# A change to a kernel

A Trainium2 kernel in raw Bass. Each change is traced through the code before it is run; then its result is given, and at the end why.

## The inputs

From the reference program:

~~~python
kernel_name = 'mk_recurrent_d1_jaxref_r8_7c90e2'
_drawn_inputs = setup_inputs
def setup_inputs(seed: int=0):
    np.random.seed(seed)
    _w = jnp.asarray
    def _L0_attn_setup():
        import jax, jax.numpy as jnp
        import numpy as np
        D_MODEL = 256
        NUM_HEADS = 16
        HEAD_DIM = D_MODEL // NUM_HEADS
        SCALE = HEAD_DIM ** (-0.5)
        ALPHA = 1.0
        key = jax.random.key(seed)
        ks = jax.random.split(key, 9)
        B, T = (2, 256)
        s = 0.02
        w = lambda k: jax.random.normal(k, (D_MODEL, D_MODEL), jnp.float32) * s
        b = lambda k: jax.random.normal(k, (D_MODEL,), jnp.float32) * s
        return {'x': jax.random.normal(ks[0], (B, T, D_MODEL), jnp.float32), 'q_w': w(ks[1]), 'q_b': b(ks[2]), 'k_w': w(ks[3]), 'k_b': b(ks[4]), 'v_w': w(ks[5]), 'v_b': b(ks[6]), 'o_w': w(ks[7]), 'o_b': b(ks[8])}
    _L0_attn_in = _L0_attn_setup()
    def _L0_ffn_setup():
        import jax, jax.numpy as jnp
        import numpy as np
        NUM_EXPERTS = 8
        HIDDEN = 256
        INTER = 256
        TOP_K = 2
        key = jax.random.key(seed)
        ks = jax.random.split(key, 7)
        hidden_states = jax.random.normal(ks[0], (4, 256, HIDDEN), dtype=jnp.float32)
        gate_w = jax.random.normal(ks[1], (HIDDEN, NUM_EXPERTS), dtype=jnp.float32) * 0.02
        fc1_w = jax.random.normal(ks[2], (NUM_EXPERTS, HIDDEN, INTER), dtype=jnp.float32) * 0.02
        fc1_b = jnp.zeros((NUM_EXPERTS, INTER), dtype=jnp.float32)
        fc2_w = jax.random.normal(ks[3], (NUM_EXPERTS, INTER, HIDDEN), dtype=jnp.float32) * 0.02
        fc2_b = jnp.zeros((NUM_EXPERTS, HIDDEN), dtype=jnp.float32)
        alpha = jax.random.normal(ks[4], (NUM_EXPERTS,), dtype=jnp.float32)
        return {'hidden_states': hidden_states, 'gate_w': gate_w, 'fc1_w': fc1_w, 'fc1_b': fc1_b, 'fc2_w': fc2_w, 'fc2_b': fc2_b, 'alpha': alpha}
    _L0_ffn_in = _L0_ffn_setup()
    _d = {'L0_attn_x': _L0_attn_in['x'], 'L0_attn_q_w': _L0_attn_in['q_w'], 'L0_attn_q_b': _L0_attn_in['q_b'], 'L0_attn_k_w': _L0_attn_in['k_w'], 'L0_attn_k_b': _L0_attn_in['k_b'], 'L0_attn_v_w': _L0_attn_in['v_w'], 'L0_attn_v_b': _L0_attn_in['v_b'], 'L0_attn_o_w': _L0_attn_in['o_w'], 'L0_attn_o_b': _L0_attn_in['o_b'], 'L0_ffn_gate_w': _L0_ffn_in['gate_w'], 'L0_ffn_fc1_w': _L0_ffn_in['fc1_w'], 'L0_ffn_fc1_b': _L0_ffn_in['fc1_b'], 'L0_ffn_fc2_w': _L0_ffn_in['fc2_w'], 'L0_ffn_fc2_b': _L0_ffn_in['fc2_b'], 'L0_ffn_alpha': _L0_ffn_in['alpha']}
    _x0 = _d['L0_attn_x']
    _d['L0_attn_x'] = jax.random.normal(jax.random.fold_in(jax.random.key(seed), 1), (4, 1024, 256), dtype=_x0.dtype)
    del _x0
    return _d
def setup_inputs(seed=0):
    import zlib
    import numpy as np
    out = dict(_drawn_inputs(seed))
    spreads = {'L0_ffn_fc1_b': (0.0, 0.8), 'L0_ffn_fc2_b': (0.0, 0.8)}
    factors = {'L0_attn_q_w': 8.0,
     'L0_attn_q_b': 8.0,
     'L0_attn_k_w': 8.0,
     'L0_attn_k_b': 8.0,
     'L0_attn_v_w': 8.0,
     'L0_attn_v_b': 8.0,
     'L0_attn_o_w': 8.0,
     'L0_attn_o_b': 8.0,
     'L0_ffn_gate_w': 8.0,
     'L0_ffn_fc1_w': 8.0,
     'L0_ffn_fc2_w': 8.0,
     'L0_ffn_alpha': 8.0}
    for name, (base, spread) in spreads.items():
        noise = np.random.default_rng([zlib.crc32(name.encode()), seed]).standard_normal(out[name].shape)
        drawn = base * np.exp(spread * noise) if base else spread * noise
        out[name] = jnp.asarray(drawn.astype(out[name].dtype))
    for name, factor in factors.items():
        out[name] = (out[name] * factor).astype(out[name].dtype)
    return out
~~~

## The kernel

This version passes the check below. Parts that the changes do not touch are left out, as marked.

~~~python
import concourse.bass as bass
from concourse import mybir
from contextlib import ExitStack
fp32 = mybir.dt.float32
bf16 = mybir.dt.bfloat16
i32 = mybir.dt.int32
ALU = mybir.AluOpType
ACT = mybir.ActivationFunctionType
AX = mybir.AxisListType
P = 128
B, T, D = 4, 1024, 256
W = D + 1
H, HD = 16, 16
E = 8
KT = D // P
TB = T // P
NT = B * TB
HQ = 4
NQ = B * H // HQ
# ... lines 20 to 22 left out
NEG = -3.0e38
BANK = 512
# ... lines 25 to 32 left out
for ib in range(TB):
    width = P * (ib + 1)
    if width > BANK:
        PIECES += [(ib, 0, h, 1, BANK) for h in range(HQ)]
        width -= BANK
    PIECES += [(ib, P * (ib + 1) - width, h, BANK // width, width) for h in range(0, HQ, BANK // width)]
NP = len(PIECES)
TYPES = [[[(0, h, 0)] for h in range(HQ)]]
for jb in range(1, TB // 2):
    TYPES.append([[(jb, h, 0), (TB - jb, h, T - P * jb)] for h in range(HQ)])
TYPES.append([[(TB // 2, h, 0), (TB // 2, h + 1, T // 2)] for h in range(0, HQ, 2)])
NTY = len(TYPES)
UNITS = [(k, n, parts) for k, units in enumerate(TYPES) for n, parts in enumerate(units)]
NU = 2 * len(UNITS)
LAST_OF_TYPE = [2 * sum(len(u) for u in TYPES[:k + 1]) for k in range(NTY)]
SLOT = {(k, u): HQ * (k % 2) + ((u + 2) % HQ if k == 0 else u) for k, u, _ in UNITS}
NSLOT = 2 * HQ
# ... lines 50 to 56 left out
PIECE_BANKS = SCORE_BANKS = 3
assert len(BATCH_AFTER) == len(ITEMS_BEFORE_BATCH) == NTY and len(ITEMS_AFTER) == NU
# ... lines 59 to 68 left out
def stream(ahead, more=2):
    items = [("piece", ahead, i) for i in range(AHEAD if ahead else 0, NP)]
    items += [("piece", ahead + 1, i) for i in range(AHEAD_OF_MAXIMA)] + [("maxima", ahead, 0)]
    items += [("piece", ahead + 1, i) for i in range(AHEAD_OF_MAXIMA, AHEAD)]
    return [item for item in items if item[1] <= more]
PRO = len(stream(0))
SKIP = 16
WIN = len(stream(1))
assert WIN % PIECE_BANKS == 0 and NU % SCORE_BANKS == 0 and WIN == sum(ITEMS_AFTER)
AUG = 3
ROUNDS = 4
FIRST_TAIL = 1 + AUG * ROUNDS
LAST_ITEM = PRO + 1 + WIN * (NQ - 2) + len(stream(1, more=1))
MOVE_FROM = 2
PADS_FROM = MOVE_FROM + 1
# ... lines 84 to 100 stand in the diff
assert CHUNKS * CT == TB
PLAIN = 1
HALF = CT // 2
WARMING = 16
FIRST_BANK = (6, 3)
ZERO_TILES = E
KEY_WEIGHTS = ("wk", "kb")
WEIGHTS = ("wq", "qb", "wv", "gate")
CONSTS = ("idb", "mask", "maskT")
LATE_CONSTS = ("num", "before", "alpha", "wo", "ob", "vb")
NCONST = len(CONSTS) + len(LATE_CONSTS) + 2 * AUG
DEEP = 4
DEEP_Y = 8
# ... lines 114 to 135 stand in the diff
    items = stream(1, more=NQ - 1 - q)
    return items[:COUNTS_AT] + [("counts", 0, 0)] + items[COUNTS_AT:] if q == 0 else items
def items_at(i, n):
    steps = 8 * CHUNKS * (B - PLAIN)
    at = 8 * i + n
    count = lambda k: max(0, -(-(k - SKIP) * PRO // (steps - SKIP)))
    return count(at + 1) - count(at)
def is_last(q):
    return isinstance(q, int) and q == NQ - 1
def in_turn(ahead, what):
    for m in range(AHEAD_OF_PRODUCT):
        ahead(m)
    for m in range(NT // 2):
        what(m)
        if m + AHEAD_OF_PRODUCT < NT // 2:
            ahead(m + AHEAD_OF_PRODUCT)
def attention_moe_kernel(nc, x, wqT, wkT, wvT, woT, qb, kb, vb, ob, gate, w1, b1, w2, b2, alpha,
# ... lines 153 to 156 left out
    with ctx:
# ... lines 158 to 161 left out
        k_parts = nc.dram_tensor("k_parts", [NSPLIT, NQ * QF, T], bf16).ap()
        q_parts = nc.dram_tensor("q_parts", [NSPLIT, NQ * QF, T], bf16).ap()
        xn_dram = nc.dram_tensor("xn_dram", [B * T, D], fp32).ap()
        a_dram = nc.dram_tensor("a_dram", [B * D, T], fp32).ap()
        sum_dram = nc.dram_tensor("sum_dram", [NQ * HQ, T], fp32).ap()
        inv_dram = nc.dram_tensor("inv_dram", [NQ * HQ, T], fp32).ap()
        xs_dram = nc.dram_tensor("xs_dram", [(SLOTS + E) * P, W], fp32).ap()
# ... lines 169 to 182 left out
        w1_sb = sb("w1_sb", [P, E * KT, D])
# ... lines 184 to 190 left out
        v_all = sb("v_all", [P, NQ, TB, QF])
# ... lines 192 to 194 left out
        tile_expert = sb("tile_expert", [P, SLOTS], i32)
        y_row_of = sb("y_row_of", [P, SLOTS], i32)
# ... lines 197 to 204 left out
        ARENA = 16 * 1024 + CH
        arena = sb("arena", [P, ARENA])
        at = [0]
        def cut(cols, dt=fp32):
            words = cols if dt == fp32 else cols // 2
            a = arena[:, at[0]:at[0] + words]
            at[0] += words
            assert at[0] <= ARENA
            return a if dt == fp32 else a.bitcast(dt)
        def cut_parts():
            return [cut(NSPLIT * BANK, bf16).rearrange("p (s t) -> p s t", s=NSPLIT) for _ in range(4)]
        parts = [cut_parts()]
        xnT = [cut(KT * BANK).rearrange("p (k t) -> p k t", k=KT) for _ in range(CHUNKS)]
        last_parts = at[0]
        parts += [cut_parts()]
        after_probs = at[0]
        xb = [cut(CT * D).rearrange("p (t d) -> p t d", d=D) for _ in range(CHUNKS)]
        xnb = [cut(CT * D).rearrange("p (t d) -> p t d", d=D) for _ in range(CHUNKS)]
        whole = [[cut(BANK) for _ in range(4)] for _ in range(CHUNKS)]
        at[0] = ARENA - 2 * E * D
        gat = [cut(NT * E).rearrange("p (t e) -> p t e", e=E) for _ in range(6)]
        counts = cut(2 * NT * E).rearrange("p (h t e) -> p h t e", h=2, e=E)
        ahead_in, of_tile = counts[:, 0, :, :], counts[:, 1, :, :]
        col = [cut(NT) for _ in range(8)]
        need = cut(E * NT).rearrange("p (e k) -> p e k", e=E)
        ahead = cut(E * E).rearrange("p (e f) -> p e f", e=E)
        full = cut(SLOTS * (E - 1)).rearrange("p (n e) -> p n e", e=E - 1)
        some = [cut(E) for _ in range(3)]
        pad_f, past = [cut(E) for _ in range(2)]
        expert_f = cut(SLOTS)
        picked_b = cut(NT * E, bf16).rearrange("p (t e) -> p t e", e=E)
        tiles, base, upto = some
        upto_tile = gat[5]
        slot_f = cut(NT * 2).rearrange("p (t k) -> p t k", k=2)
        at[0] = 0
        probs = [cut(T) for _ in range(NSLOT)]
        assert at[0] == after_probs and HQ * T <= last_parts
        oT = cut(T)
        ob_rows = oT[:, 0:D].bitcast(bf16).rearrange("p (h d) -> p h d", h=2)
        ob_rest = oT[:, D:2 * D]
        vb_wide = probs[NSLOT - 1][:, T - D:T]
        ob_parts = oT[:, 2 * D:2 * D + NSPLIT * D // 2].bitcast(bf16).rearrange("p (s d) -> p s d", s=NSPLIT)
        inverse = cut(KT * T).rearrange("p (k t) -> p k t", k=KT)
        x_move = cut(CH * W).rearrange("p (t d) -> p t d", d=W)
        assert at[0] <= ARENA - 2 * E * D
        at[0] = ARENA - 2 * E * D
        b1_sb = cut(E * D).rearrange("p (e n) -> p e n", e=E)
# ... lines 252 to 262 stand in the diff
        ya = cut_pairs(DEEP)
        assert at[0] <= NSLOT * T
        at[0] = NSLOT * T + T
        ya += cut_pairs(DEEP_Y - DEEP)
        assert at[0] <= ARENA
        at[0] = 0
        gsum = [cut(2 * D) for _ in range(DEEP)]
        so = [cut(2 * D) for _ in range(DEEP)]
        assert at[0] <= after_moe
        aug = sb("aug", [P, 2 * AUG, HQ, T], bf16)
        k_aug = [aug[:, n, :, :] for n in range(AUG)]
        q_aug = [aug[:, AUG + n, :, :] for n in range(AUG)]
# ... lines 275 to 277 left out
        v_q = [sb(f"v_q{n}", [P, TB, HQ, 2 * HD]) for n in range(AUG)]
        sums = sb("sums", [P, B, P])
        mxa = sb("mxa", [P, HQ, TB + TB // 2])
        mrest = sb("mrest", [P, HQ, TB])
        msplit = sb("msplit", [P, NSPLIT * TB * HQ], bf16)
        mT = sb("mT", [NSPLIT * TB * HQ, P], bf16)
# ... lines 284 to 290 left out
        def bank(n, k=1):
            return ps[:, n * BANK:(n + k) * BANK]
        def piece_bank(base, i):
            return bank(((base if isinstance(base, int) else PRO) + i) % PIECE_BANKS)
        def score_bank(q, i):
            return bank(i % 6) if is_last(q) else bank(PIECE_BANKS + i % SCORE_BANKS)
# ... lines 297 to 307 left out
        passed = sem("passed")
        gap_ready = sem("gap_ready"); gexp_ready = sem("gexp_ready")
        picked = sem("picked"); counts_out = sem("counts_out"); shares_ready = sem("shares_ready")
        route_step = sem("route_step"); summed = sem("summed"); bases_ready = sem("bases_ready"); routed = sem("routed")
# ... lines 312 to 314 left out
        moe_w_in = sem("moe_w_in")
        ones_set = sem("ones_set"); vq_ready = sem("vq_ready")
        aug_in = [sem(f"aug_in{n}") for n in range(AUG)]
        piece_done = sem("piece_done"); piece_used = sem("piece_used")
        m_split = sem("m_split"); mT_ready = sem("mT_ready"); m_in = sem("m_in")
        s_done = sem("s_done"); exp_done = sem("exp_done")
        pv_done = sem("pv_done"); o_out = sem("o_out")
        o_stored = sem("o_stored"); sums_in = sem("sums_in"); inverse_ready = sem("inverse_ready")
        inverse_out = sem("inverse_out"); inverse_in = sem("inverse_in"); a_normed = sem("a_normed")
        xg_in = [sem(f"xg_in{n}") for n in range(CH)]
        t1_done = sem("t1_done"); xgT_out = sem("xgT_out"); l1_done = sem("l1_done"); h_out = sem("h_out")
        g_done = sem("g_done"); w1_ready = sem("w1_ready"); l2_done = sem("l2_done")
        y_out = sem("y_out"); y_stored = [sem(f"y_stored{n}") for n in range(STEP)]
# ... lines 328 to 353 left out
        def _(sp):
            for c in range(CHUNKS):
                sp.sem_inc(parts_out[c], 16 * 4)
                sp.sem_inc(xn_out[c], 16)
            sp.sem_inc(o_stored, 16 * 2 * HQ)
            def load_x_chunk(b, c):
                sp.dma_start(xb[c], x_t[:, bass.ds(TB * b + CT * c, CT), :]).then_inc(x_in[c], 16)
# ... lines 361 to 363 left out
            sp.sem_inc(x_in[0], 16)
# ... lines 365 to 377 left out
            def store_normalised(i, b, c):
                sp.wait_ge(xn_ready, i + 1)
                sp.wait_ge(xn_half, 1)
                sp.dma_start(xn_t[:, bass.ds(TB * b + CT * c, CT), :], xnb[c]).then_inc(xn_out[c], 16)
# ... lines 382 to 424 left out
            def store_head(q, h):
                sp.wait_ge(o_out, q + 2)
                row = 2 * HD * h
                sp.dma_start(a_dram[bass.ds(QF * q + HD * h, HD), :], oT[row:row + HD, :]).then_inc(o_stored, 16)
# ... lines 429 to 436 left out
            def load_sums(lo, hi):
                sp.wait_ge(o_stored, 16 * 2 * HQ * (HQ * hi + 1))
# ... lines 439 to 442 left out
            def load_inverses(n, b, first, count):
                sp.wait_ge(inverse_out, 16 * n + 16)
                if b > 0:
                    sp.wait_ge(a_normed, b)
                per = P // HD
                for g in range(first, first + count):
                    row = inv_dram[KT * per * b + g:KT * per * b + g + 1, :]
                    sp.dma_start(inverse[HD * g:HD * (g + 1), :, :],
                                 bass.AP(row.tensor, row.offset, [[0, HD], [per * T, KT], [1, T]])
                                 ).then_inc(inverse_in, 16)
# ... lines 453 to 462 left out
            def window(q, n, also=lambda: None):
                if q + 2 < NQ:
                    for g in range(2 * len(K_PART)):
                        sp.wait_ge(s_done, NU * q + 1 + PACE * g // 2)
                        load_rows(q + 2, (n + 2) % AUG, g)
# ... lines 468 to 470 left out
                if q + 1 < NQ:
                    load_maxima(q + 1, (n + 1) % AUG)
            window(0, 0)
            per = E // ROUNDS
            for q in range(1, FIRST_TAIL):
                window(q, q % AUG)
                t, r = (q - 1) // AUG, (q - 1) % AUG
                if r < per:
                    e = per * t + r
                    for dst, src in ((w1_sb, w1), (w2_sb, w2)):
                        sp.dma_start(dst[:, e * KT:(e + 1) * KT, :],
                                     src[e, :, :].rearrange("(k p) n -> p k n", p=P)).then_inc(moe_w_in, 16)
                else:
                    sp.wait_ge(routed, 1)
                    sp.wait_ge(pads_ready, 1)
                    for dst, src in ((b1_sb, b1), (b2_sb, b2)):
                        sp.dma_start(dst[:, per * t:per * (t + 1), :],
                                     src[:, per * t:per * (t + 1), :]).then_inc(moe_w_in, 16)
            load_sums(0, B - 1)
            for q in range(FIRST_TAIL, NQ - 1):
                window(q, q % AUG)
            sp.wait_ge(scattered, 16 * 2 * NT)
            sp.wait_ge(xs_zero, 32 + 16 * E)
            def load_tile(n, j):
                sp.wait_ge(t1_done, n + 1)
                if n >= CH:
                    sp.wait_ge(row_taken, n - CH + 1)
                sp.dma_start(x_move[:, j, :], xs_dram[bass.ts(n, P), :]).then_inc(xg_in[j], 16)
            for j in range(CH):
                load_tile(j, j)
            window(NQ - 1, (NQ - 1) % AUG)
            store_inverses(0, 0, B - 1)
            sp.wait_ge(vq_ready, HQ * (B - 1) + 1)
            load_a(0)
            load_inverses(0, 0, 0, P // HD)
            load_a(1)
            load_a(2)
            def load_x_pair(m):
                sp.dma_start(x_all[:, bass.ts(m, 2), :], x_t[:, bass.ts(m, 2), :]).then_inc(x_all_in, 16)
            pairs = iter(range(NT // 2))
            for n in range(CH, SLOTS):
                load_tile(n, n % CH)
                if n in range(5, 9):
                    load_inverses(0, 1, 2 * (n - 5), 2)
                elif n in range(9, 13):
                    store_head(NQ - 1, n - 9)
                elif n == 14:
                    load_sums(B - 1, B)
                elif n == 15:
# ... lines 520 to 527 stand in the diff
                    if n == X_PAIRS_BESIDE[0]:
                        sp.wait_ge(s_done, NU * NQ + 1)
                    load_x_pair(next(pairs))
            def load_y(m, j):
                sp.dma_start(ya[j].rearrange("p t k d -> p t (k d)"), y_t[:, 2 * m:2 * m + 2, :]).then_inc(ya_in[j], 16)
            for j in range(STEP):
                sp.wait_ge(y_stored[j], 16 * len(range(j, SLOTS, STEP)))
# ... lines 535 to 546 left out
        def _(pool):
            pool.sem_inc(split_done, 8)
            nc.gpsimd.memset(zeros, 0.0).then_inc(zeros_set, 1)
            for n in range(AUG):
# ... lines 551 to 557 left out
            with pool.Fori(0, B) as b:
# ... lines 559 to 564 left out
            def next_v(q, n):
                pool.wait_ge(pv_done, NTY * q + 3)
                take_v(q + 1, (n + 1) % AUG)
# ... lines 568 to 576 left out
            pool.dma_start(xs_t[:, SLOTS - ZERO_TILES:SLOTS, 1:W], many_zeros(ZERO_TILES)).then_inc(xs_zero, 16)
            pool.dma_start(xs_t[:, SLOTS - ZERO_TILES:SLOTS, 0:1], spare[:, :, 0:1].bitcast(fp32),
# ... lines 579 to 600 left out
            pool.sem_inc(summed, 1)
# ... lines 602 to 615 left out
            pool.sem_inc(routed, 1)
            next_v(1, 1)
            def clear_pads(e, q):
# ... lines 619 to 623 left out
                nc.gpsimd.indirect_dma_start(
                    out=xs_dram, in_=blank[:, 0:W], in_offset=None,
                    out_offset=bass.IndirectOffsetOnAxis(ap=pad_slot[:, e:e + 1], axis=0)).then_inc(xs_zero, 16)
# ... lines 627 to 662 left out
            for n in range(SLOTS):
# ... lines 664 to 667 left out
                nc.gpsimd.indirect_dma_start(
                    out=y_dram, in_=ysb[n % STEP], in_offset=None,
                    out_offset=bass.IndirectOffsetOnAxis(ap=y_row_of[:, n:n + 1], axis=0)).then_inc(y_stored[n % STEP], 16)
        @block.scalar
        def _(act):
            act.sem_inc(proj_out, 2)
            act.sem_inc(exp_done, SCORE_BANKS)
            act.sem_inc(o_out, 1)
            act.sem_inc(xgT_out, 2)
# ... lines 677 to 679 left out
            def take_transposed(i, c, k):
                act.wait_ge(xpose_done, 2 * i + k + 3)
                nc.scalar.activation(xnT[c][:, k, :], bank(6), ACT.Copy).then_inc(xT_ready, 1)
# ... lines 683 to 694 left out
            def take_values(i, b, c, t):
# ... lines 696 to 698 left out
                nc.scalar.activation(logits[:, TB * b + CT * c + t, :], bank(7)[:, D:D + E], ACT.Copy).then_inc(v_out, 1)
            def chunk(b, c, more):
                i = CHUNKS * b + c
                act.wait_ge(parts_out[c], 64 * b + 64)
                for n, (side, m) in enumerate(SIDES):
# ... lines 704 to 708 left out
                    elif i > 0:
# ... lines 710 to 731 left out
            def evacuate(q):
                act.wait_ge(o_stored, 16 * 2 * HQ * (q + 1))
                act.wait_ge(pv_done, NTY * q + NTY + 3)
                nc.scalar.activation(oT, bank(6, 2), ACT.Copy).then_inc(o_out, 1)
            def window(q, first=False):
                for i in range(NU):
# ... lines 738 to 741 left out
                    if k == 0 and i == 0:
                        act.wait_ge(pv_done, NTY * q + 1)
                    elif k == 0 and SLOT[k, u] == 0 and i % 2 == 0:
                        act.wait_ge(pv_done, NTY * q + 3)
                    elif k > 1 and u == 0 and i % 2 == 0:
                        act.wait_ge(pv_done, NTY * q + k + 2)
                    act.wait_ge(s_done, NU * q + i + 2)
                    nc.scalar.activation(probs[SLOT[k, u]][:, half], score_bank(q, i), ACT.Exp).then_inc(exp_done, 1)
                    if i == EVACUATE and 0 < q < NQ - 1:
# ... lines 751 to 755 left out
            for q in range(1, NQ):
                window(q)
            nc.scalar.activation(std[:, :], veps[:, :], ACT.Gelu)
            def x_evacuate(n, j):
                act.wait_ge(t1_done, n + 1 + CH)
                nc.scalar.activation(xgT[j % CH], bank(j % 2)[:, 0:D], ACT.Copy).then_inc(xgT_out, 1)
            def gelu(n, j):
                act.wait_ge(h_out, n + 3)
# ... lines 764 to 776 stand in the diff
                act.wait_ge(ya_in[m % DEEP_Y], 16 * (m // DEEP_Y) + 16)
                if m >= DEEP:
                    act.wait_ge(sg_done, m - DEEP + 1)
                for i in range(2):
                    ins = nc.scalar.activation(gsum[j][:, i * D:(i + 1) * D], ya[m % DEEP_Y][:, i, 0, :], ACT.Identity,
                                               scale=weight[:, 2 * m + i, 0:1])
# ... lines 783 to 788 left out
        def _(dve):
            dve.sem_inc(piece_used, PIECE_BANKS)
            dve.sem_inc(h_out, 2)
            dve.sem_inc(y_out, 2)
            def statistics(i, b, c):
                dve.wait_ge(x_in[c], 16 * b + 16)
                if not isinstance(i, int) or i >= CHUNKS:
# ... lines 796 to 802 left out
                dve.sem_inc(passed, 1)
# ... lines 804 to 814 left out
            def rest(i, c, n):
# ... lines 816 to 818 left out
                nc.vector.scalar_tensor_tensor(whole[c][n], bank(4 + n % 2), (kbs_sb, qb_sb)[side][:, m:m + 1],
# ... lines 820 to 830 left out
            mparts = [msplit[:, s * TB * HQ:(s + 1) * TB * HQ].rearrange("p (h t) -> p h t", t=TB)
                      for s in range(NSPLIT)]
            def reduce_piece(s, banks, piece):
# ... lines 834 to 837 left out
                if masked_by_vector(piece):
                    if lo > 0:
                        low = HQ + h // heads - (h + heads - 1)
                        dve.wait_ge(piece_used, s - low + PIECE_BANKS + 1)
                    for head in range(heads):
                        row = banks[:, head * width:(head + 1) * width]
                        begin = mxa[:, h + head, TB // 2 + ib:TB // 2 + ib + 1] if lo > 0 else NEG
# ... lines 845 to 847 left out
                    ins.then_inc(piece_used, 1)
                else:
                    nc.vector.tensor_reduce(mxa[:, h:h + heads, col_], src, AX.X, ALU.max).then_inc(piece_used, 1)
            def split_maxima(q, s):
                dve.wait_ge(piece_used, s + PIECE_BANKS + 1)
# ... lines 853 to 859 left out
            def take_maxima(q, s, banks):
# ... lines 861 to 863 left out
                nc.vector.tensor_copy(mT[:, :], banks.bitcast(bf16)[0:NSPLIT * TB * HQ, 0:P]).then_inc(mT_ready, 1)
                dve.wait_ge(mT_ready, q + 1)
                dve.sem_inc(piece_used, 1)
            def invert_sums(b):
                nc.vector.reciprocal(sums[:, b, :], sums[:, b, :]).then_inc(inverse_ready, 1)
            def take_counts(s, banks):
# ... lines 870 to 872 left out
                dve.sem_inc(piece_used, 1)
            def follow_item(q, base, i, item):
                what, d, piece = item
# ... lines 876 to 897 left out
            nc.vector.tensor_copy(xnT[0][:, 1, :], bank(FIRST_BANK[1])).then_inc(xT_ready, 1)
# ... lines 899 to 948 left out
            def place_bases():
# ... lines 950 to 967 left out
                after(nc.vector.tensor_reduce(base, ahead, AX.X, ALU.add))
                yield
                settled()
                after(nc.vector.tensor_tensor(upto, base, tiles, ALU.add))
                nc.vector.tensor_scalar(base, base, float(P), None, ALU.mult).then_inc(bases_ready, 1)
            def place_tiles():
                settled()
                dve.wait_ge(bases_ready, 1)
                after(nc.vector.tensor_tensor(full, spread(tile_index, E - 1), over(upto[:, 0:E - 1], SLOTS),
                                              ALU.is_ge))
                yield
                settled()
                after(nc.vector.tensor_reduce(expert_f, full, AX.X, ALU.add))
                yield
                settled()
                nc.vector.tensor_copy(tile_expert[:, :], expert_f)
                row = y_row_f[:, 0:1]
                rows_of_all = bass.AP(row.tensor, row.offset, [list(row.ap[0]), [0, E]])
                after(nc.vector.tensor_tensor(pad_f, base, upto_tile[:, NT - 1, :], ALU.add))
                yield
                settled()
                after(nc.vector.scalar_tensor_tensor(pad_f, rows_of_all, 0.5, pad_f, ALU.mult, ALU.add))
                yield
                settled()
                after(nc.vector.tensor_scalar(upto, upto, float(P), None, ALU.mult))
                yield
                settled()
                after(nc.vector.tensor_tensor(upto, pad_f, upto, ALU.is_ge))
                yield
                settled()
                after(nc.vector.tensor_scalar(past, e_index, float(P), float(SLOTS * P), ALU.mult, ALU.add))
                yield
                settled()
                after(nc.vector.scalar_tensor_tensor(past, rows_of_all, 0.5, past, ALU.mult, ALU.add))
                yield
                settled()
                after(nc.vector.tensor_tensor(past, past, upto, ALU.mult))
                yield
                settled()
                after(nc.vector.tensor_tensor(pad_f, pad_f, past, ALU.max))
                yield
                settled()
                nc.vector.tensor_copy(pad_slot[:, :], pad_f).then_inc(pads_ready, 1)
            def follow(q, beside=iter(()), begin=0, every=1):
                for i, item in enumerate(items_of(q)):
                    if i >= begin and (i - begin) % every == 0:
                        next(beside, None)
# ... lines 1015 to 1018 left out
            for q in range(3, NQ - 1):
                follow(q)
            def evacuate(q):
                dve.wait_ge(o_stored, 16 * 2 * HQ * (q + 1))
                dve.wait_ge(pv_done, NTY * q + NTY + 3)
                nc.vector.tensor_copy(oT, bank(6, 2)).then_inc(o_out, 1)
            evacuate(NQ - 2)
# ... lines 1026 to 1034 stand in the diff
                dve.wait_ge(l1_done, n + 1)
                nc.vector.tensor_tensor(hid[j % CH], bank(2 + j % 2)[:, 0:D], b1_sb[:, e, :], ALU.add).then_inc(h_out, 1)
            def split_output_bias():
# ... lines 1038 to 1076 stand in the diff
                for i in range(2):
                    part = gsum[j][:, i * D:(i + 1) * D]
                    ins = nc.vector.scalar_tensor_tensor(part, ya[m % DEEP_Y][:, i, 1, :], weight[:, 2 * m + i, 1:2],
                                                         part, ALU.mult, ALU.add)
                ins.then_inc(gsum_done, 1)
            def product(m):
# ... lines 1083 to 1087 left out
                nc.vector.tensor_tensor(so[j], bank(j), gsum[j], ALU.mult).then_inc(sg_done, 1)
# ... lines 1089 to 1102 left out
        def _(pe):
            pe.sem_inc(xpose_done, 2)
            pe.sem_inc(s_done, 1)
            pe.sem_inc(pv_done, 3)
            pe.sem_inc(t1_done, CH)
            def transposes(i, c, k):
# ... lines 1109 to 1113 left out
                for t in range(CT):
                    ins = nc.tensor.transpose(bank(6 if i > 0 else FIRST_BANK[k])[:, t * P:(t + 1) * P], xnb[c][:, t, k * P:(k + 1) * P], idf[:, :])
                ins.then_inc(xpose_done, 1)
            def project(i, c, n):
# ... lines 1118 to 1120 left out
                for k in range(KT):
                    ins = nc.tensor.matmul(bank(4 + n % 2), (wk_sb, wq_sb)[side][:, k, m * P:(m + 1) * P],
                                           xnT[c][:, k, :], start=(k == 0), stop=(k == KT - 1))
                ins.then_inc(proj_done, 1)
            def values(i, c, t):
                pe.wait_ge(v_out, 4 * i + t)
                for k in range(KT):
                    ins = nc.tensor.matmul(bank(7)[:, 0:D + E], xnT[c][:, k, t * P:(t + 1) * P], wvg_sb[:, k, :],
# ... lines 1129 to 1152 left out
            def send_piece(n, s, banks, piece):
                ib, lo, h0, heads, width = PIECES[piece]
                pe.wait_ge(piece_used, s + 1)
# ... lines 1156 to 1163 left out
            def send_maxima(q, s, banks):
                pe.wait_ge(m_split, q + 1)
                pe.wait_ge(piece_used, s + 1)
                nc.tensor.transpose(banks.bitcast(bf16)[0:NSPLIT * TB * HQ, 0:P], msplit[:, :],
                                    idb[:, :]).then_inc(piece_done, 1)
            def send_counts(s, banks):
                pe.wait_ge(picked, 1)
                pe.wait_ge(piece_used, s + 1)
# ... lines 1172 to 1175 left out
            def send(q, n, s, banks, item):
                what, d, piece = item
# ... lines 1178 to 1181 left out
                else:
                    if piece == 0:
                        pe.wait_ge(aug_in[(n + d) % AUG], 192 * ((q + d) // AUG) + 192)
                    send_piece((n + d) % AUG, s, banks, piece)
            def half_unit(q, n, i):
                k, u, unit = UNITS[i // 2]
                begin, end = i % 2 * BANK, (i % 2 + 1) * BANK
# ... lines 1189 to 1192 left out
                elif i == 0:
                    pe.wait_ge(piece_used, LAST_ITEM + PIECE_BANKS)
# ... lines 1195 to 1205 left out
            def group_outputs(n, k, jb, c):
                lo, hi = max(P * jb, c * BANK), (c + 1) * BANK
                last = jb == (TB // 2 - 1 if c == 0 else TB // 2)
                for u, unit in enumerate(TYPES[k]):
# ... lines 1210 to 1216 left out
            def send_batch(q, n, k):
                if k == 0:
                    pe.wait_ge(vq_ready, q + 1)
                    pe.wait_ge(o_out, q + 1)
                pe.wait_ge(exp_done, NU * q + LAST_OF_TYPE[k] + SCORE_BANKS)
                for jb in sorted({part[0] for unit in TYPES[k] for part in unit}):
                    for c in range(2):
                        if P * jb < (c + 1) * BANK:
                            ins = group_outputs(n, k, jb, c)
                ins.then_inc(pv_done, 1)
            def window(q, n, base, items, first=False):
                sent = 0
                def send_items(count):
                    nonlocal sent
                    for _ in range(count):
                        held = q == NQ - 2 and i < MAXIMA_STEP and sent < len(items) and items[sent][0] == "maxima"
# ... lines 1233 to 1237 left out
                for i in range(NU):
# ... lines 1239 to 1245 left out
                    if b > 0:
                        send_batch(q, n, b - 1)
                    elif not first:
                        send_batch(q - 1, (n - 1) % AUG, NTY - 1)
# ... lines 1250 to 1252 left out
            def next_items(i):
                def after_step(n):
                    for _ in range(items_at(i, n)):
                        s, item = next(ahead_of_windows)
                        send(0, 0, s, piece_bank(s, 0), item)
                return after_step
            for b in range(PLAIN, B):
                for c in range(CHUNKS):
                    chunk(b, c, (B - b) * CHUNKS - c - 1, next_items(CHUNKS * (b - PLAIN) + c))
            pe.wait_ge(ones_set, AUG)
# ... lines 1263 to 1274 stand in the diff
                ins.then_inc(t1_done, 1)
            chosen = {}
            def second_expert(n, j):
                chosen[2] = pe.value_load(tile_expert[0:1, bass.ds(n, 1)], min_val=0, max_val=E - 1)
            def hidden(n, j):
                pe.wait_ge(xgT_out, n + 3)
                pe.wait_ge(w1_ready, n + 1)
                pe.wait_ge(h_out, n + 1)
                for m in range(KT):
                    for k in range(KT):
                        ins = nc.tensor.matmul(bank(2 + j % 2)[:, m * P:(m + 1) * P],
                                               w1_now[j % 2][:, k, m * P:(m + 1) * P], xgT[j % CH][:, k * P:(k + 1) * P],
                                               start=(k == 0), stop=(k == KT - 1))
# ... lines 1288 to 1300 stand in the diff
                                               start=(k == 0), stop=(k == KT - 1))
                    ins.then_inc(vb_done, 1)
                pe.wait_ge(g_done, n + 1)
                pe.wait_ge(y_out, n + 1)
                for k in range(KT):
# ... lines 1306 to 1312 stand in the diff
                t, j = m // PAIRS, m % PAIRS
                pe.wait_ge(a_normed, t + 1)
                if m >= DEEP:
                    pe.wait_ge(sg_done, m - DEEP + 1)
                nc.tensor.matmul(bank(j), before_sb[:, P:2 * P], ob_rows.rearrange("p h d -> p (h d)"),
                                 start=True, stop=False)
                for i in range(2):
                    for k in range(KT):
                        tokens = slice((2 * j + i) * P, (2 * j + i + 1) * P)
                        ins = nc.tensor.matmul(bank(j)[:, i * D:(i + 1) * D], a_all[:, t, k, tokens],
                                               wo_sb[:, k, :], start=False, stop=(i == 1 and k == KT - 1))
                ins.then_inc(s_proj, 1)
def kernel(**inputs):
# ... lines 1326 to 1339 left out
    heads = lambda a: np.ascontiguousarray(np.broadcast_to(a[:, None, :], (a.shape[0], HQ, T))).astype(bf)
    low = np.tril(np.ones((P, P), bool))
    ahead = np.tril(np.ones((E, E)), -1).reshape(-1)
    shape_numbers = np.concatenate([np.arange(E), P * np.arange(NT), ahead, np.arange(SLOTS)])
# ... lines 1344 to 1383 left out
~~~

## The check

Each version is built for the chip and then run in the instruction-level simulator with its race detector on. The run must end, and the outputs must be finite and agree with the reference within bounds. A version can fail by a data race, a semaphore race, a deadlock, NaN or inf, wrong values, a read of memory that it has not written, or a refusal by the build. The simulator fills memory that was never written with NaN and refuses most reads of bytes that still belong to an earlier tile.

## Change 1, to the kernel above

~~~diff
--- before.py
+++ after.py
@@ -84,17 +84,16 @@
 PADS_STEP = 31
 SLOTS = (2 * B * T + E * (P - 1)) // P
 CH = 4
+EARLY = 2
 INVERT_BESIDE = 12
 SPLIT_BESIDE = 15
 TURN_BIAS = 1
 STEP = 2 * CH
-STRAIGHT = 3 * STEP
-LOOP_END = (SLOTS - 1) // STEP
 MOVES = [NT * r // (FIRST_TAIL - MOVE_FROM) for r in range(FIRST_TAIL - MOVE_FROM + 1)]
 assert max(b - a for a, b in zip(MOVES, MOVES[1:])) <= CH
 PIECE = 2 * P
 A_PIECES = KT * T // PIECE
-NORMALISE_BESIDE = {tile + n: (b, n) for b, tile in ((1, 12), (2, 28), (3, 50)) for n in range(A_PIECES)}
+NORMALISE_BESIDE = {tile + n: (b, n) for b, tile in ((1, 12), (2, 31), (3, 50)) for n in range(A_PIECES)}
 X_PAIRS_BESIDE = range(25, SLOTS, 3)
 CT = BANK // P
 CHUNKS = 2
@@ -114,22 +113,11 @@
 PAIRS = TB // 2
 assert DEEP == PAIRS
 AHEAD_OF_PRODUCT = 2
-def rnd_of(n, j):
-    return n // CH if isinstance(n, int) else LOOP_ROUND[0] * (STEP // CH) + j // CH
-LOOP_ROUND = [None]
-def skewed(eng, stages):
-    def straight(tiles):
-        for n in tiles:
-            for what, ahead in stages:
-                if 0 <= n + ahead < SLOTS:
-                    what(n + ahead, n + ahead)
-    straight(range(-CH, STRAIGHT))
-    with eng.Fori(STRAIGHT // STEP, LOOP_END) as t:
-        LOOP_ROUND[0] = t
-        for j in range(STEP):
-            for what, ahead in stages:
-                what(STEP * t + j + ahead, j + ahead)
-    straight(range(LOOP_END * STEP, SLOTS))
+def skewed(stages, begin):
+    for n in range(begin, SLOTS):
+        for what, ahead in stages:
+            if 0 <= n + ahead < SLOTS:
+                what(n + ahead, (n + ahead) % STEP)
 def first_item(q):
     return PRO + WIN * q + (q > 0)
 def items_of(q):
@@ -252,11 +240,13 @@
         b2_sb = cut(E * D).rearrange("p (e n) -> p e n", e=E)
         at[0] = 0
         xg = [x_move[:, j, 1:W] for j in range(CH)]
+        at[0] = len(TYPES[-1]) * T
         xgT = [cut(D) for _ in range(CH)]
+        w1_now = [cut(KT * D).rearrange("p (k n) -> p k n", k=KT) for _ in range(2)]
+        assert at[0] <= HQ * T
         hid = [cut(D) for _ in range(CH)]
-        w1_now = [cut(KT * D).rearrange("p (k n) -> p k n", k=KT) for _ in range(2)]
         ysb = [cut(D) for _ in range(STEP)]
-        assert at[0] <= NSLOT * T
+        assert at[0] <= NSLOT * T - D
         at[0] = after_moe = DEEP * 4 * D
         def cut_pairs(n):
             return [cut(4 * D).rearrange("p (t k d) -> p t k d", t=2, k=2) for _ in range(n)]
@@ -520,8 +510,8 @@
                     load_a(B - 1)
                 elif n == 20:
                     store_inverses(1, B - 1, B)
-                elif n in range(26, 30):
-                    load_inverses(0, 2, 2 * (n - 26), 2)
+                elif n in range(30, 34):
+                    load_inverses(0, 2, 2 * (n - 30), 2)
                 elif n in range(46, 50):
                     load_inverses(1, B - 1, 2 * (n - 46), 2)
                 if n in X_PAIRS_BESIDE:
@@ -764,13 +754,16 @@
                 nc.scalar.activation(hid[j % CH], hid[j % CH], ACT.Gelu).then_inc(g_done, 1)
             def take_weights(n, j):
                 e = act.value_load(tile_expert[0:1, bass.ds(n, 1)], min_val=0, max_val=E - 1)
-                if not isinstance(n, int) or n >= 2:
-                    act.wait_ge(l1_done, n - 1)
-                    act.sem_inc(passed, 1)
+                act.wait_ge(w1_ready, n)
+                act.wait_ge(l1_done, n - 1)
                 nc.scalar.activation(w1_now[j % 2], w1_sb[:, bass.ds(e * KT, KT), :], ACT.Copy).then_inc(w1_ready, 1)
-            act.wait_ge(piece_used, LAST_ITEM + PIECE_BANKS)
             act.wait_ge(moe_w_in, 16 * 2 * AUG * ROUNDS)
-            skewed(act, ((x_evacuate, 3), (gelu, 2), (take_weights, 4)))
+            x_evacuate(2, 2)
+            take_weights(2, 2)
+            gelu(0, 0)
+            gelu(1, 1)
+            take_weights(3, 3)
+            skewed(((x_evacuate, 3), (gelu, 2), (take_weights, 4)), 0)
             nc.scalar.activation(std[:, :], veps[:, :], ACT.Silu)
             def scale_first(m):
                 j = m % DEEP
@@ -1026,9 +1019,21 @@
             dve.wait_ge(sums_in, 16)
             for b in range(B - 1):
                 invert_sums(b)
+            def take_first_weights(n):
+                e = dve.value_load(tile_expert[0:1, bass.ds(n, 1)], min_val=0, max_val=E - 1)
+                nc.vector.tensor_copy(w1_now[n], w1_sb[:, bass.ds(e * KT, KT), :]).then_inc(w1_ready, 1)
+            def x_evacuate_first(n):
+                dve.wait_ge(t1_done, n + 1 + CH)
+                nc.vector.tensor_copy(xgT[n], bank(n)[:, 0:D]).then_inc(xgT_out, 1)
+            dve.wait_ge(moe_w_in, 16 * 2 * AUG * ROUNDS)
+            dve.wait_ge(pv_done, NTY * (NQ - 1) + 3 + 3)
+            for n in range(EARLY):
+                take_first_weights(n)
+            for n in range(EARLY):
+                x_evacuate_first(n)
             evacuate(NQ - 1)
             def take_row(n, j):
-                dve.wait_ge(xg_in[j % CH], 16 * rnd_of(n, j) + 16)
+                dve.wait_ge(xg_in[j % CH], 16 * (n // CH) + 16)
                 nc.vector.tensor_copy(y_row_of[:, bass.ds(n, 1)], x_move[:, j % CH, 0:1].bitcast(i32)).then_inc(row_taken, 1)
             def h_evacuate(n, j):
                 e = dve.value_load(tile_expert[0:1, bass.ds(n, 1)], min_val=0, max_val=E - 1)
@@ -1038,39 +1043,44 @@
                 dve.wait_ge(o_stored, 16 * 2 * HQ * (NQ + 1))
                 dve.wait_ge(vb_done, 1)
                 nc.vector.tensor_tensor(ob_sb[:, :], ob_sb[:, :], bank(5)[:, 0:D], ALU.add).then_inc(ob_step, 1)
+                yield
                 nc.vector.memset(ob_rows, 0.0).then_inc(ob_step, 1)
+                yield
                 dve.wait_ge(ob_step, 2)
                 nc.vector.tensor_copy(ob_parts[:, 0, :], ob_sb[:, :]).then_inc(ob_step, 1)
+                yield
                 dve.wait_ge(ob_step, 3)
                 nc.vector.tensor_tensor(ob_rest, ob_sb[:, :], ob_parts[:, 0, :], ALU.subtract).then_inc(ob_step, 1)
+                yield
                 dve.wait_ge(ob_step, 4)
                 nc.vector.tensor_copy(ob_parts[:, 1, :], ob_rest).then_inc(ob_step, 1)
+                yield
                 dve.wait_ge(ob_step, 5)
                 nc.vector.tensor_tensor(ob_parts[:, 2, :], ob_rest, ob_parts[:, 1, :], ALU.subtract).then_inc(ob_step, 1)
+                yield
                 dve.wait_ge(ob_step, 6)
                 for s in range(NSPLIT):
                     row = slice(32 * s, 32 * s + 1)
                     nc.vector.tensor_copy(ob_rows[row, :, :], over(ob_parts[row, s, :], 2)).then_inc(ob_split, 1)
+                    yield
             def y_evacuate(n, j):
-                if isinstance(n, int) and n == INVERT_BESIDE:
+                if n == INVERT_BESIDE:
                     dve.wait_ge(sums_in, 32)
                     invert_sums(B - 1)
-                if isinstance(n, int) and n == TURN_BIAS + 2:
+                if n == TURN_BIAS + 2:
                     dve.wait_ge(vb_turned, 1)
                     nc.vector.tensor_copy(vb_wide, bank(4)[:, 0:D]).then_inc(vb_out, 1)
-                if isinstance(n, int) and n == SPLIT_BESIDE:
-                    split_output_bias()
                 e = dve.value_load(tile_expert[0:1, bass.ds(n, 1)], min_val=0, max_val=E - 1)
                 dve.wait_ge(l2_done, n + 1)
-                if not isinstance(n, int):
-                    dve.wait_ge(y_stored[j % STEP], 16 * LOOP_ROUND[0])
-                elif n >= STEP:
+                if n >= STEP:
                     dve.wait_ge(y_stored[j % STEP], 16 * (n // STEP))
                 nc.vector.tensor_tensor(ysb[j % STEP], bank(6 + j % 2)[:, 0:D], b2_sb[:, e, :], ALU.add).then_inc(y_out, 1)
+                if n >= SPLIT_BESIDE:
+                    next(splitting, None)
             dve.wait_ge(pv_done, NTY * NQ + 3)
-            dve.wait_ge(moe_w_in, 16 * 2 * AUG * ROUNDS)
             dve.wait_ge(routed, 1)
-            skewed(dve, ((take_row, 3), (h_evacuate, 2), (y_evacuate, 0)))
+            splitting = split_output_bias()
+            skewed(((take_row, 3), (h_evacuate, 2), (y_evacuate, 0)), -CH)
             def add_second(m):
                 j = m % DEEP
                 dve.wait_ge(y_scaled, m + 1)
@@ -1263,12 +1273,8 @@
             pe.wait_ge(proj_out, 4 * CHUNKS * B + 2)
             for q in range(NQ):
                 window(q, q % AUG, first_item(q), items_of(q), first=q == 0)
-            send_batch(NQ - 1, (NQ - 1) % AUG, NTY - 1)
-            pe.wait_ge(piece_used, LAST_ITEM + PIECE_BANKS)
-            pe.wait_ge(moe_w_in, 16 * 2 * AUG * ROUNDS)
-            pe.wait_ge(routed, 1)
             def x_transpose(n, j):
-                pe.wait_ge(xg_in[j % CH], 16 * rnd_of(n, j) + 16)
+                pe.wait_ge(xg_in[j % CH], 16 * (n // CH) + 16)
                 for k in range(KT):
                     ins = nc.tensor.transpose(bank(j % 2)[:, k * P:(k + 1) * P], xg[j % CH][:, k * P:(k + 1) * P],
                                               idf[:, :])
@@ -1288,13 +1294,13 @@
                 ins.then_inc(l1_done, 1)
             def expert_out(n, j):
                 e = chosen[2]
-                if isinstance(n, int) and n == 0:
+                if n == 0:
                     pe.wait_ge(o_out, NQ + 1)
-                if isinstance(n, int) and n == TURN_BIAS:
+                if n == TURN_BIAS:
                     for k in range(KT):
                         ins = nc.tensor.transpose(bank(4)[:, k * P:(k + 1) * P], vb_sb[:, k * P:(k + 1) * P], idf[:, :])
                     ins.then_inc(vb_turned, 1)
-                if isinstance(n, int) and n == TURN_BIAS + 4:
+                if n == TURN_BIAS + 4:
                     pe.wait_ge(vb_out, 1)
                     for k in range(KT):
                         ins = nc.tensor.matmul(bank(5)[:, 0:D], vb_wide[:, k * P:(k + 1) * P], wo_sb[:, k, :],
@@ -1306,7 +1312,15 @@
                     ins = nc.tensor.matmul(bank(6 + j % 2)[:, 0:D], hid[j % CH][:, k * P:(k + 1) * P],
                                            w2_sb[:, e * KT + k, :], start=(k == 0), stop=(k == KT - 1))
                 ins.then_inc(l2_done, 1)
-            skewed(pe, ((x_transpose, 3), (hidden, 2), (second_expert, 0), (expert_out, 0)))
+            for n in range(EARLY):
+                x_transpose(n, n)
+            send_batch(NQ - 1, (NQ - 1) % AUG, NTY - 1)
+            pe.wait_ge(moe_w_in, 16 * 2 * AUG * ROUNDS)
+            pe.wait_ge(routed, 1)
+            hidden(0, 0)
+            x_transpose(2, 2)
+            hidden(1, 1)
+            skewed(((x_transpose, 3), (hidden, 2), (second_expert, 0), (expert_out, 0)), 0)
             pe.wait_ge(y_out, SLOTS + 2)
             pe.wait_ge(ob_split, NSPLIT)
             for m in range(NT // 2):
~~~

### Trace

1. Hunks in order.
 - Constants: `EARLY = 2`. `STRAIGHT`, `LOOP_END` and the `Fori` go, and b=2 normalising starts at tile 31.
 - `skewed(stages, begin)` is now fully unrolled, with j = n % 8.
 - Arena: xgT and w1_now move to word 2048, and hid and ysb follow.
 - SP: inverses for b=2 load at n = 30..33.
 - ACT: the `piece_used` wait goes, `take_weights` waits on w1_ready, and tiles 2 and 3 are primed by hand.
 - DVE: it takes weights 0 and 1 and evacuates x tiles 0 and 1 before `evacuate(NQ - 1)`. The bias split becomes a generator.
 - PE: x_transpose 0 and 1 come before the last batch; then hidden(0), x_transpose(2), hidden(1), and the skewed loop.

2. Sizes. SLOTS = 9208 // 128 = 71, NTY = 5, NU = 36, LAST_OF_TYPE = [8, 16, 24, 32, 36]. The last type has 2 units, in slots 0 and 1. xgT takes words 2048..3072 and w1_now 3072..4096, so `at[0] <= HQ * T` holds with equality. hid takes 4096..5120 and ysb 5120..7168, below 7936, where vb_wide begins. All asserts hold.

3. Does an early DVE write hit live probabilities? xgT and w1_now lie in slots 2 and 3, last read by type 2 of q = 15. pv_done starts at 3, and batch k of q brings it to 5q + k + 4. `pv_done, NTY * (NQ - 1) + 3 + 3` = 81 is reached by batch 2. Batch 3 reads slots 4..7 and batch 4 reads slots 0 and 1, so the bytes are free. hid and ysb lie in slots 4..6 and are written after `pv_done, NTY * NQ + 3` or later. Closed.

4. Are banks 0 and 1 free for x_transpose(0) and (1), now issued before the last batch? With `bank(i % 6)` the last scores there are i = 30 and 31. `send_batch` for k = 3 waits for exp_done of NU*q + 32 + 3, which is exp 31. The b > 0 branch sends batches 0..3 inside the window; the exact BATCH_AFTER steps are left out. Scores 32..35 use banks 2..5 and the last batch uses bank 7. Closed.

5. Is tile_expert ready for the DVE's early `value_load`? The DVE wrote it before the `pads_ready` increment. SP waits on `routed` and `pads_ready` before the bias loads that complete moe_w_in, and the DVE waits for the full `16 * 2 * AUG * ROUNDS`. That wait also covers w1_sb and b1_sb.

6. w1_ready. The DVE raises it to 1 and 2. ACT's take_weights(2) first waits for w1_ready >= 2 and l1_done >= 1. ACT's increment therefore follows both DVE increments, and w1_now[0] has been read by hidden(0). take_weights(3) waits for 3 and l1_done 2. For tile 70 the waits are 70 and 69. This hand-over between engines is ordered.

7. xgT_out, the other semaphore that changes engine. ACT adds 2 at the start. `x_evacuate_first(0)` and `(1)` on the DVE add one each, then ACT's `x_evacuate(2, 2)` adds one.
 - hidden(0) waits for `xgT_out, n + 3` = 3, so only evacuation 0 is needed.
 - PE then issues x_transpose(2), whose only wait is `xg_in[2]` >= 16, and t1_done becomes 7.
 - ACT's x_evacuate(2) waits only for `t1_done, n + 1 + CH` = 7, then increments xgT_out.
 - hidden(1) waits for xgT_out >= 4.
 Does anything place evacuation 1 before ACT's increment? t1_done = 7 carries PE's knowledge at that point: xgT_out >= 3, w1_ready >= 1, h_out >= 1 (initially 2), and the exps of the last batch. Evacuation 1 follows evacuation 0 in the DVE's strict FIFO, so seeing evacuation 0 complete does not show evacuation 1 complete. ACT's earlier `moe_w_in` wait says nothing about it either.

8. Could another wait in hidden(1) close it? Its waits are xgT_out 4, w1_ready 2 and h_out 2. Both DVE weight copies precede evacuation 0 in the queue, so w1_ready 2 does not cover evacuation 1. `o_out, NQ + 1`, which follows evacuation 1, is first waited for in expert_out(0), after hidden(1). Thus the value 4 can be made from evacuations 0 and 1 or from 0 and 2, the latter leaving xgT[1] unwritten when hidden(1) reads it. In likely timing evacuation 1 ends long before, since batch 4 stands between the transposes and hidden(0), so the numbers would come out right. The order is still not established.

9. Is the steady state sound? x_transpose(n+3) writes bank (n+3) % 2 after hidden(n+1) waited for xgT_out n+4, which frees that bank. xgT[n % 4] is rewritten after transpose n, which follows hidden(n-2). From tile 2 on, every increment comes from ACT, so only the hand-over is open.

10. Deadlock walk. DVE evacuations 0 and 1 need t1_done 5 and 6, from PE before batch 4. Batch 4 needs only exps. ACT's take_weights(2) needs hidden(0). gelu(0) and gelu(1) need h_out 3 and 4, from h_evacuate after hidden(0) and (1). hidden(2) needs h_out 3, w1_ready 3 and xgT_out 5, all reachable. take_row(0) runs at n = -3 and lets SP load tile 4. At the end, n = 70 runs expert_out and y_evacuate, and the ahead stages stop at SLOTS. No cycle appears.

11. SP move. Loads for b=2 at n = 30..33 wait for a_normed 2, from pieces beside tiles 12..19. Tile 33's load needs transpose 29, which needs nothing from tile 31's store. For b=3, loads at 46..49 follow pieces 31..38. The consuming lines are left out, but the printed waits leave no cycle.

12. Bias split. The generator first advances at n = 15; vb_done comes from n = 5 and the head stores from SP's n = 9..12. Its six single yields and the rows of the last loop are spent well before 70, and PE still waits on `ob_split`. The ya tiles over hid, ysb and vb_wide are loaded after all y_stored waits; `so` over xgT and w1_now is written after the hidden matmuls. The unrolled code makes more `value_load` calls, of the form the straight sections already used.

13. Weighing. Layout, banks, weights and progress close on printed lines. The open place is xgT_out: unordered DVE and ACT increments can each meet hidden(1)'s wait for 4. That would be reported as a semaphore race before any wrong value; the residual doubt is whether the detector judges possible orders or only the one that ran. The forecast is a semaphore race.

Verdict before the run: it fails with a semaphore race (chance of passing: 35 in 100).

### Result

The version failed with a semaphore race.

~~~text
SemaphoreRace: Activation (I-3795) increments semaphore 174:xgT_out from 4 to 5 and is not ordered after PE (I-15328)'s wait for it >= 4, which can be met by DVE (I-7695) (incremented it to 4) and also by this update: on hardware the wait may pass after either.
~~~

## Trying a fix

Steps 7 and 8 found this. PE's `xgT_out` wait for 4 is `hidden(1, 1)`'s; the DVE increment to 4 is `x_evacuate_first(1)`'s, and Activation's from 4 to 5 is `x_evacuate(2, 2)`'s. ACT must see both DVE evacuations complete before its own; a count of `EARLY + 2` supplies that.

~~~diff
--- before.py
+++ after.py
@@ -759,4 +759,5 @@
                 nc.scalar.activation(w1_now[j % 2], w1_sb[:, bass.ds(e * KT, KT), :], ACT.Copy).then_inc(w1_ready, 1)
             act.wait_ge(moe_w_in, 16 * 2 * AUG * ROUNDS)
+            act.wait_ge(xgT_out, EARLY + 2)
             x_evacuate(2, 2)
             take_weights(2, 2)
~~~

Before its own evacuation ACT has added only its initial 2, so the count 4 needs both DVE increments. ACT's increment to 5 is then ordered after all that PE's wait counts. No cycle arises: transposes 0 and 1 precede the last batch and the DVE evacuations need nothing from ACT's tile 2. `w1_ready` already has such a wait. The residual risk is a second fault in the moved inverse loads or left-out normalising lines. Chance of passing: 84 in 100.

The patched version passed the check.

The run confirms that the added wait removes the reported race and that no second fault shows in this check; the patched version was not run on a chip. It cures the fault, giving up only the freedom of ACT's evacuation 2, and of the ACT work queued behind it, to run before DVE's evacuation 1 completes. The wait need not be ACT's own: a PE wait for 4 before `x_transpose(2, 2)` would also place ACT's increment after both DVE increments, because ACT waits for that transpose through `t1_done`.

## Why change 1 failed

For a wait for at least a count, an increment that the wait did not count is safe when it is ordered after the wait, or after the increments that the wait counted. This is the race detector's rule, and the message applies it. Before the change every increment of `xgT_out` came from ACT, whose own order protected these lines. That engines synchronise only through semaphores is stated in the Trainium skill's architecture page.

On a chip the faulty order would let hidden(1) read `xgT[1]` before its copy. Timing makes that unlikely, since the last batch and hidden(0) stand between, but nothing forbids it (not run).

The trace in hindsight. Step 7 decided it and step 8 shut the other ways out; both hold. The batch placement in step 4 and the consuming lines in step 11 rest on left-out code, as those steps say.

The result settles step 13's doubt: the detector judges orders that could occur, since in the run DVE had in fact made the 4. The message does not bear on the layout, bank and deadlock steps. The patched version passed the check, so no failure that the simulator can show was hidden there.

To carry over. When more than one engine increments a counting semaphore, check for each wait that every increment it does not count is ordered after all of those it counts, not just the first, or after the wait itself.
